# A change to a kernel

A Trainium2 kernel in raw Bass. Each change is traced through the code before it is run; then its result is given, and at the end why.

## The inputs

From the reference program:

~~~python
kernel_name = 'mk_decoder_postln_d1_seqx_r4_3b62a7'
~~~

The reference program's inputs, by name, type and shape:

~~~text
x: float32 [16, 256, 512]
ctx_2048: float32 [16, 256, 512]
L0_attn_Wq: float32 [3, 512, 512]
L0_attn_Wk: float32 [3, 512, 512]
L0_attn_Wv: float32 [3, 512, 512]
L0_attn_fc_w: float32 [512, 512]
L0_attn_fc_b: float32 [512]
L0_xattn_gamma: float32 []
L0_ffn_W_up: float32 [2048, 512]
L0_ffn_W_gate: float32 [2048, 512]
L0_ffn_W_down: float32 [512, 2048]
~~~

## The kernel

This version passes the check below. Parts that the changes do not touch are left out, as marked.

~~~python
from contextlib import ExitStack
import concourse.bass as bass
from concourse import mybir
F32 = mybir.dt.float32
F16 = mybir.dt.float16
ACT = mybir.ActivationFunctionType
ALU = mybir.AluOpType
AXX = mybir.AxisListType.X
RMAX = bass.bass_isa.ReduceOp.max
P = 128
EPS_LN = 1e-5
EPS_Q = 1e-8
class Signal:
    def __init__(self, sem, per, by=1):
        self.sem, self.per, self.by = sem, per, by
    def at(self, batch, count):
        return (batch * self.per + count) * self.by
def decoder_layer(nc, x, xT, ctx_n, ctx_t, wq, wk, wv, fcT, fcb, gamma, wu, wg, wd, out):
    B, N, E = x.shape
    H = wq.shape[0]
    F = wu.shape[1]
    KT = E // P
    MT = N // P
    DH = 32
    XH = N // DH
    HG = P // DH
    FT = F // P
    PAIRS = FT // 2
    assert (E, N, XH, PAIRS, H, MT, KT) == (512, 256, 8, 8, 3, 2, 4)
    TOP = 1024.0
    DOWN = 2.0 ** -14
    WTOP = 4096.0
    QS = 64.0
    KTOP = 4096.0
    MROW = 4096.0
    X2S = 32.0
    HS = 2.0 ** -13
    ESC = 1.0 / (DOWN * TOP ** 3 * E ** 0.5)
    ASC = 1.0 / (DOWN * WTOP * H * TOP ** 2)
    XSC = 1.0 / (QS * KTOP * DH ** 0.5)
    DSC = 1.0 / (HS * X2S * X2S)
    BLOCKS = [("G", 0, 0), ("G", 0, 1), ("G", 1, 0), ("G", 1, 1), ("S", 0, 0), ("G", 2, 0), ("G", 2, 1),
              ("S", 1, 0), ("S", 2, 0)] + [("V", h, m) for h in range(H) for m in range(MT)]
    GV = [j for j, b in enumerate(BLOCKS) if b[0] != "S"]
    SB = [j for j, b in enumerate(BLOCKS) if b[0] == "S"]
    NBLK = len(BLOCKS)
    NGV = len(GV)
    TILES = XH * KT
    GT = TILES // MT
    XT = (12, 14)
# ... lines 51 to 57 left out
    with ExitStack() as ctx:
        def sb(name, shape, dt):
            return ctx.enter_context(nc.sbuf_tensor(name, shape, dt))
        def signal(name, per, by=1):
            return Signal(ctx.enter_context(nc.semaphore(name)), per, by)
        bank = {n: ctx.enter_context(nc.psum_tensor("bank_" + n, [P, 512], F32))
                for n in ("L0", "L1", "S0", "S1", "U", "G", "O", "T")}
        L = [bank["L0"], bank["L1"]]
        S = [bank["S0"], bank["S1"]]
        BANK = ([bank["U"], bank["G"]] + L) * 4
        BANK = BANK[:NBLK] + [L[1], L[0]]
        T16 = bank["T"][:, :].bitcast(F16)
        def s1_tiles(i, j):
            if isinstance(i, int) and i == 1:
                late = NBLK - S1_BLOCKS // 2
                return range(2 * (j - late), 2 * (j - late + 1)) if j >= late else range(0)
            return s1_of[j]
        def s1_banks(t, ffn):
            return S if t < S1_BLOCKS else [S[1]] if ffn else L + [S[1]]
        def s1_bank(t, ffn):
            banks = s1_banks(t, ffn)
            return banks[(t if t < S1_BLOCKS else t - S1_BLOCKS) % len(banks)]
        def s2_banks(ffn):
            return [S[0]] if ffn else [S[0], bank["U"], bank["G"]]
        A = sb("score_matrix", [P, 2, H, KT, E], F16)
        Bm = sb("value_matrix", [P, 2, H, KT, E], F16)
        Wu = sb("ternary_up", [P, KT, F], F16)
        Wg = sb("ternary_gate", [P, KT, F], F16)
        Wd = sb("ternary_down", [P, FT, E], F16)
        stage = sb("stage", [P, 1024], F32)
        xTs = sb("xT_split", [P, 2, KT, N], F16)
        xn = sb("x_rows", [P, MT, E], F32)
        work_a = sb("work_a", [P, 6144], F32)
        work_b = sb("work_b", [P, 6144], F32)
        work_c = sb("work_c", [P, 8192], F32)
        keys_t = sb("ctx_columns", [P, KT, N], F32)
        ksplit = sb("key_split", [P, 2, MT, E], F16)
        Gs = work_a[:, 0:2048].bitcast(F16).rearrange("p (b s k n) -> p b s k n", b=2, s=2, k=KT)
        Vs = work_a[:, 2048:5120].bitcast(F16).rearrange("p (s h m e) -> p s h m e", s=2, h=H, m=MT)
        we = work_a[:, 5120:6144].rearrange("p (b m n) -> p b m n", b=2, m=MT)
        den = work_a[:, 5120:5632]
        x1 = work_b[:, 0:1024].rearrange("p (m e) -> p m e", m=MT)
        hl = work_b[:, 1024:2048].bitcast(F16).rearrange("p (s m e) -> p s m e", s=2, m=MT)
        Qst = work_b[:, 2048:4096].bitcast(F16).rearrange("p (h e) -> p h e", h=XH)
        Kst = work_b[:, 4096:6144].bitcast(F16).rearrange("p (h e) -> p h e", h=XH)
        Pe = work_c[:, 0:2048].rearrange("p (v e) -> p v e", v=HG)
        Pe_too = work_c[:, 6144:8192].rearrange("p (v e) -> p v e", v=HG)
        Psum = work_c[:, 2048:4096].rearrange("p (v e) -> p v e", v=HG)
        x2 = work_c[:, 4096:5120].rearrange("p (m e) -> p m e", m=MT)
        x2T = work_c[:, 5120:6144].bitcast(F16).rearrange("p (s k n) -> p s k n", s=2, k=KT)
        hs = work_c[:, 6144:7168].bitcast(F16).rearrange("p (b s e n) -> p b s e n", b=2, s=2, e=2)
        th = work_c[:, 7168:8192].rearrange("p (b e) -> p b e", b=2)
        ws = sb("weight_split", [P, 2, H, MT, N], F16)
        fcb_b = sb("fcb_b", [P, E], F32)
        gam = sb("gam", [P, 1], F32)
        ones = sb("ones", [P, P], F32)
        id16 = sb("id16", [P, P], F16)
        id32 = sb("id32", [P, P], F32)
        mhalf = sb("mhalf", [P, MT], F32)
        eps = sb("eps", [P, MT], F32)
        nm = sb("neg_max_rows", [GT, MT, 2, P], F16)
        xmx = sb("cross_max", [P, TILES], F32)
        cm = sb("col_max", [P, H, MT], F32)
        nb = sb("exp_bias", [P, H, MT], F32)
        sm = sb("exp_sum", [P, H, MT], F32)
        rs = sb("exp_sum_inv", [P, H, MT], F32)
        r4 = sb("weight_scale", [P, H, MT], F32)
        bst = [sb(f"bn{r}", [P, MT, 6], F32) for r in range(3)]
        mv = [sb(f"mean_var{r}", [P, MT, 2], F32) for r in range(3)]
        ve = [sb(f"var_eps{r}", [P, MT], F32) for r in range(3)]
        rstd = [sb(f"rstd{r}", [P, MT], F32) for r in range(3)]
        sc = sb("scales", [P, 24], F32)
        (am_x, amr_x, inv_x, s_x, sq_x, esc, asc, am_c, amr_c, inv_c, s_c, xsc, c_esc, c_asc, am_w, amr_w,
         inv_w, s_w) = (sc[:, n:n + 1] for n in range(18))
        part = sb("abs_parts", [P, 3, 16], F32)
        tot = sb("abs_total", [P, 3], F32)
        wmax = sb("matrix_max", [P, 2, H], F32)
        mean_w = sb("weight_mean", [P, 3], F32)
        thr = sb("threshold", [P, 3], F32)
        nthr = sb("neg_threshold", [P, 3], F32)
        fsc = sb("ffn_scales", [P, 4], F32)
        half_u, gd, dsc = (fsc[:, n:n + 1] for n in range(3))
        wd_place = Wd[:, :, :].rearrange("p k e -> p (k e)").bitcast(F32)
        ring = [work_a[:, 0:2048], work_a[:, 2048:4096], work_a[:, 4096:6144],
                wd_place[:, 0:2048], wd_place[:, 2048:4096]]
        raw = [Bm[:, :, :, :, :].rearrange("p s h k e -> p (s h k e)").bitcast(F32), work_b[:, :]]
        stg = work_c[:, :].rearrange("p (c f) -> p c f", c=4)
        consts = signal("consts", 0)
        small_ld = signal("small_ld", 0, 16)
        w_ld = [signal(f"w_ld{n}", 0, 16) for n in range(5)]
        ab_mm = signal("ab_mm", 0)
        ab_ev = signal("ab_ev", 0)
        f_ld = [signal(f"f_ld{n}", 0, 16) for n in range(4)]
        f_abs = signal("f_abs", 0)
        f_tot = signal("f_tot", 0)
        f_mm = signal("f_mm", 0)
        prep = signal("prep", 0)
        am_w_rdy = signal("am_w_rdy", 0)
        amr_w_rdy = signal("amr_w_rdy", 0)
        sw_rdy = signal("sw_rdy", 0)
        ab_hi = signal("ab_hi", 0)
        ab_lo = signal("ab_lo", 0)
        quant = signal("quant", 0)
        krow = signal("krow", 0)
        xT_ld = signal("xT_ld", 1, 16)
        am_x_rdy = signal("am_x_rdy", 1)
        amr_x_rdy = signal("amr_x_rdy", 1)
        xs_step = signal("xs_step", 5)
        xT_hi = signal("xT_hi", 1)
        xT_lo = signal("xT_lo", 1)
        xn_ld = signal("xn_ld", 1, 16)
        xb_rdy = signal("xb_rdy", 1)
        l_mm = signal("l_mm", NBLK + MT)
        gv_hi = signal("gv_hi", NGV)
        gv_lo = signal("gv_lo", NGV)
        cmax = signal("cmax", H)
        bias_rdy = signal("bias_rdy", H)
        e_done = signal("e_done", H)
        sum_inv = signal("sum_inv", H)
        wsc_rdy = signal("wsc_rdy", H)
        w_hi = signal("w_hi", H)
        w_lo = signal("w_lo", H)
        y1_rdy = signal("y1_rdy", MT)
        x1_rdy = signal("x1_rdy", 1)
        q_hi = signal("q_hi", 1)
        q_lo = signal("q_lo", 1)
        q_st = [signal(f"q_st{g}", 3 * HG, 16) for g in range(MT)]
        c_ld = signal("c_ld", 1, 16)
        am_c_rdy = signal("am_c_rdy", 1)
        amr_c_rdy = signal("amr_c_rdy", 1)
        cs_step = signal("cs_step", 3)
        k_hi = signal("k_hi", 1)
        k_lo = signal("k_lo", 1)
        k_st = [signal(f"k_st{g}", 3 * HG, 16) for g in range(MT)]
        ct_ld = signal("ct_ld", 1, 16)
        xsc_rdy = signal("xsc_rdy", 1)
        s1_mm = signal("s1_mm", TILES)
        s1_max = signal("s1_max", TILES)
        nt_mm = signal("nt_mm", MT)
        nm_hi = signal("nm_hi", MT)
        nm_lo = signal("nm_lo", MT)
        nm_st = signal("nm_st", 2 * MT, 16)
        s2_mm = signal("s2_mm", TILES)
        s2_exp = signal("s2_exp", TILES)
        p_add = [signal(f"p_add{k}", TILES // 2) for k in range(2)]
        pv_mm = signal("pv_mm", 8)
        den_mm = signal("den_mm", MT)
        den_inv = signal("den_inv", 2 * MT)
        o_read = signal("o_read", MT)
        x1_copy = signal("x1_copy", 1)
        y2_rdy = signal("y2_rdy", MT)
        x2_rdy = signal("x2_rdy", 1)
        x2_hi = signal("x2_hi", 1)
        x2_lo = signal("x2_lo", 1)
        xt_mm = signal("xt_mm", 2)
        xt_ev = signal("xt_ev", 2)
        u_mm = signal("u_mm", PAIRS)
        g_mm = signal("g_mm", PAIRS)
        th_rdy = signal("th_rdy", PAIRS)
        t_rdy = signal("t_rdy", PAIRS)
        p_rdy = signal("p_rdy", PAIRS)
        h_hi = signal("h_hi", PAIRS)
        h_lo = signal("h_lo", PAIRS)
        dn_mm = signal("dn_mm", PAIRS)
        y3_rdy = signal("y3_rdy", MT)
        out_rdy = signal("out_rdy", 1)
        out_st = signal("out_st", 1, 16)
        ln_st = [signal(f"ln_st{r}", MT) for r in range(3)]
        ln_ag = [signal(f"ln_ag{r}", MT) for r in range(3)]
        ln_ve = [signal(f"ln_ve{r}", 1) for r in range(3)]
        ln_rs = [signal(f"ln_rs{r}", 1) for r in range(3)]
        block = ctx.enter_context(nc.Block())
        pause, pause_x, pause_c = (sc[:, n:n + 1] for n in (18, 19, 20))
        def run_stages(eng, stage_of):
            flags = lambda i: (i < B, 1 <= i <= B, 2 <= i <= B + 1, i + 1 < B, i >= 3)
            for i in range(3):
                stage_of(i, *flags(i))
            with eng.Fori(3, B - 1) as i:
                stage_of(i, *flags(3))
            for i in range(B - 1, B + 3):
                stage_of(i, *flags(i))
        def exp_tiles(u, ffn):
            return Pe if ffn or u % 2 == 0 else Pe_too
        def add_tile(eng, ops, b, n, ffn):
            v = n % HG
            tiles = exp_tiles(n // HG, ffn)
            added = p_add[n % 2]
            eng.wait_ge(s2_exp.sem, s2_exp.at(b, n + 1))
            if n % GT < HG:
                if v < 2:
                    eng.wait_ge(den_mm.sem, den_mm.at(b, n // GT))
                ops.tensor_tensor(Psum[:, v, :], tiles[:, v, :], ones[:, 0:1].to_broadcast([P, E]),
                                  ALU.mult).then_inc(added.sem, 1)
            else:
                eng.wait_ge(added.sem, added.at(b, (n - HG) // 2 + 1))
                ops.tensor_tensor(Psum[:, v, :], Psum[:, v, :], tiles[:, v, :], ALU.add).then_inc(added.sem, 1)
        SEQ = [(wq, 0), (wk, 0), (wq, 1), (wk, 1), (wq, 2), (wk, 2), (fcT, None), (wv, 0), (wv, 1), (wv, 2)]
        SLOT = [0, 1, 2, 3, 4, 0, 1, 2, 3, 4]
        LOADS = [1] * 10
        loads_of = lambda n: sum(LOADS[m] for m in range(n + 1) if SLOT[m] == SLOT[n])
        SLOT_READ = {5: KT, 6: KT, 7: 2 * KT, 8: 2 * KT, 9: 3 * KT}
        B_SPLIT = (2, 3, 4)
        F_SUM = (7, 18)
        ring_of = lambda n: ring[SLOT[n]]
        @block.sync
        def _(sp):
            def load_w(n):
                w, h = SEQ[n]
                src = (w[h] if h is not None else w).rearrange("(k p) e -> p k e", p=P)
                if n in SLOT_READ:
                    sp.wait_ge(ab_mm.sem, ab_mm.at(0, SLOT_READ[n]))
                dst = ring_of(n)[:, :].rearrange("p (k e) -> p k e", k=KT)
                for k in range(0, KT, KT // LOADS[n]):
                    rows = slice(k, k + KT // LOADS[n])
                    sp.dma_start(dst[:, rows, :], src[:, rows, :]).then_inc(w_ld[SLOT[n]].sem, 16)
            def load_f(m, c):
                src = [wu, wg, wd][m].rearrange("(k p) f -> p k f", p=P)
                sp.wait_ge(quant.sem, quant.at(0, 4 * (m - 1) + c + 1)) if m else None
                if m < 2:
                    sp.dma_start(stg[:, c, :], src[:, c, :]).then_inc(f_ld[c].sem, 16)
                else:
                    sp.dma_start(stg[:, c, :].rearrange("p (k e) -> p k e", e=E),
                                 src[:, 4 * c:4 * c + 4, :]).then_inc(f_ld[c].sem, 16)
            for n in range(2):
                load_w(n)
            sp.dma_start(stage[:, :].rearrange("p (k n) -> p k n", k=KT),
                         xT[0].rearrange("(k p) n -> p k n", p=P)).then_inc(xT_ld.sem, 16)
            for n in range(2, 4):
                load_w(n)
            for c in range(4):
                load_f(0, c)
            for n in range(4, 10):
                load_w(n)
            sp.dma_start(fcb_b[:, :], fcb.partition_broadcast(P)).then_inc(small_ld.sem, 16)
            sp.dma_start(gam[:, :], gamma.partition_broadcast(P)).then_inc(small_ld.sem, 16)
            for c in range(4):
                load_f(1, c)
            for c in range(4):
                load_f(2, c)
            def stages(i, att, cross, ffn, nxt, last_out):
                b, f = i - 1, i - 2
                if cross:
                    sp.wait_ge(consts.sem, 7)
                    sp.wait_ge(pv_mm.sem, pv_mm.at(b - 1, 8))
                    sp.dma_start(keys_t[:, :, :], ctx_t[b].rearrange("(k p) n -> p k n", p=P)).then_inc(
                        ct_ld.sem, 16)
                if att:
                    sp.wait_ge(consts.sem, 7)
                    sp.wait_ge(xT_lo.sem, xT_lo.at(i, 1))
                    sp.dma_start(stage[:, :].rearrange("p (m e) -> p m e", m=MT),
                                 ctx_n[i].rearrange("(m p) e -> p m e", p=P)).then_inc(c_ld.sem, 16)
                if last_out:
                    sp.wait_ge(consts.sem, 7)
                    sp.wait_ge(out_rdy.sem, out_rdy.at(i - 3, 1))
                    sp.dma_start(out[i - 3].rearrange("(m p) e -> p m e", p=P), x2[:, :, :]).then_inc(
                        out_st.sem, 16)
                if att:
                    sp.wait_ge(consts.sem, 7)
                    sp.wait_ge(x1_copy.sem, x1_copy.at(i - 1, 1))
                    sp.dma_start(xn[:, :, :], x[i].rearrange("(m p) e -> p m e", p=P)).then_inc(xn_ld.sem, 16)
                if nxt:
                    sp.wait_ge(consts.sem, 7)
                    sp.wait_ge(k_lo.sem, k_lo.at(i, 1))
                    sp.dma_start(stage[:, :].rearrange("p (k n) -> p k n", k=KT),
                                 xT[i + 1].rearrange("(k p) n -> p k n", p=P)).then_inc(xT_ld.sem, 16)
                if cross:
                    for grp in range(MT):
                        for s in range(2):
                            rdy = (nm_hi, nm_lo)[s]
                            sp.wait_ge(rdy.sem, rdy.at(b, grp + 1))
                            sp.dma_start(Qst[96 + s:97 + s, HG * grp:HG * (grp + 1), :].rearrange(
                                "p h (t c) -> p (h t) c", c=P), nm[:, grp, s, :]).then_inc(nm_st.sem, 16)
                if att:
                    for grp in range(MT):
                        if cross:
                            sp.wait_ge(s2_mm.sem, s2_mm.at(b, GT * (grp + 1)))
                        for src, dst, order, done, rdy in ((ksplit, Kst, (0, 0, 1), k_st[grp], k_lo),
                                                           (hl, Qst, (0, 1, 0), q_st[grp], q_lo)):
                            sp.wait_ge(rdy.sem, rdy.at(i, 1))
                            for j, s in enumerate(order):
                                for hd in range(HG):
                                    sp.dma_start(dst[32 * j:32 * j + 32, HG * grp + hd, :],
                                                 src[32 * hd:32 * hd + 32, s, grp, :]).then_inc(done.sem, 16)
            run_stages(sp, stages)
            sp.wait_ge(consts.sem, 7)
            sp.wait_ge(out_st.sem, out_st.at(B - 1, 1))
        @block.gpsimd
        def _(pool):
            g = nc.gpsimd
            g.memset(ones[:, :], 1.0).then_inc(consts.sem, 1)
            g.memset(mhalf[:, :], -0.5).then_inc(consts.sem, 1)
            g.memset(eps[:, :], EPS_LN).then_inc(consts.sem, 1)
            g.memset(id16[:, :], 0.0).then_inc(consts.sem, 1)
            g.memset(id32[:, :], 0.0).then_inc(consts.sem, 1)
            pool.wait_ge(consts.sem, consts.at(0, 5))
            for t in (id16, id32):
                g.affine_select(out=t[:, :], in_=t[:, :], compare_op=ALU.not_equal, fill=1.0, base=0,
                                pattern=[[-1, P]], channel_multiplier=1).then_inc(consts.sem, 1)
            def all_max(rdy, done, dst, src, b, k=1):
                pool.wait_ge(rdy.sem, rdy.at(b, k))
                if not isinstance(b, int):
                    g.tensor_tensor(pause_c if rdy is am_c_rdy else pause_x, mhalf[:, 0:1], mhalf[:, 0:1],
                                    ALU.add)
                g.partition_all_reduce(dst, src, P, RMAX).then_inc(done.sem, 1)
            def rstd_of(r, b):
                pool.wait_ge(ln_ag[r].sem, ln_ag[r].at(b, MT))
                g.tensor_tensor(ve[r][:, :], mv[r][:, :, 1], eps[:, :], ALU.add).then_inc(ln_ve[r].sem, 1)
                pool.wait_ge(ln_ve[r].sem, ln_ve[r].at(b, 1))
                g.tensor_tensor(rstd[r][:, :], ve[r][:, :], mhalf[:, :], ALU.pow).then_inc(ln_rs[r].sem, 1)
            all_max(am_x_rdy, amr_x_rdy, amr_x, am_x, 0)
            all_max(am_w_rdy, amr_w_rdy, amr_w, am_w, 0, 1)
            all_max(am_w_rdy, amr_w_rdy, amr_w, am_w, 0, 2)
            pool.wait_ge(ab_lo.sem, ab_lo.at(0, 2 * H))
            g.memset(Kst[96:98, :, :], MROW).then_inc(krow.sem, 1)
            pool.wait_ge(krow.sem, krow.at(0, 1))
            pool.wait_ge(small_ld.sem, small_ld.at(0, 2))
            def stages(i, att, cross, ffn, nxt, last_out):
                b, f = i - 1, i - 2
                if last_out:
                    rstd_of(2, i - 3)
                if ffn:
                    rstd_of(1, f)
                if att:
                    all_max(am_c_rdy, amr_c_rdy, amr_c, am_c, i)
                    pool.wait_ge(xn_ld.sem, xn_ld.at(i, 1))
                    g.tensor_tensor(xn[:, :, :], xn[:, :, :],
                                    fcb_b[:, :].rearrange("p (a e) -> p a e", a=1).to_broadcast([P, MT, E]),
                                    ALU.add).then_inc(xb_rdy.sem, 1)
                if nxt and not cross:
                    all_max(am_x_rdy, amr_x_rdy, amr_x, am_x, i + 1)
                for u in range(8):
                    if u == 2 and att:
                        rstd_of(0, i)
                    if u == 5 and nxt and cross:
                        all_max(am_x_rdy, amr_x_rdy, amr_x, am_x, i + 1)
                    if cross:
                        for v in range(0, HG, 1 if ffn else 2):
                            add_tile(pool, g, b, u * HG + v, ffn)
            run_stages(pool, stages)
        @block.scalar
        def _(act):
            a = nc.scalar
            def split_hi(dst, n, h):
                act.wait_ge(sw_rdy.sem, sw_rdy.at(0, n + 1))
                if n:
                    act.wait_ge(ab_lo.sem, ab_lo.at(0, H))
                a.activation(dst[:, 0, h].rearrange("p k e -> p (k e)"), raw[n][:, h * KT * E:(h + 1) * KT * E],
                             ACT.Copy, scale=s_w).then_inc(ab_hi.sem, 1)
            def xT_split_hi(b):
                act.wait_ge(xs_step.sem, xs_step.at(b, 3))
                a.activation(xTs[:, 0].rearrange("p k n -> p (k n)"), stage[:, :], ACT.Copy,
                             scale=s_x).then_inc(xT_hi.sem, 1)
# ... lines 410 to 417 left out
            def stages(i, att, cross, ffn, nxt, last_out):
                b, f = i - 1, i - 2
                def weight_hi(h):
                    act.wait_ge(wsc_rdy.sem, wsc_rdy.at(i, h + 1))
                    for m in range(MT):
                        last = a.activation(ws[:, 0, h, m, :], we[:, h % 2, m, :], ACT.Copy,
                                            scale=r4[:, h, m:m + 1])
                    last.then_inc(w_hi.sem, 1)
                for j, (kind, h, m) in enumerate(BLOCKS):
                    if isinstance(i, int) and i == 0 and j in B_SPLIT:
                        split_hi(Bm, 1, B_SPLIT.index(j))
                    if att:
# ... lines 430 to 439 left out
                        else:
                            dst = (Gs[:, h % 2, 0, 2 * m:2 * m + 2, :].rearrange("p k n -> p (k n)")
                                   if kind == "G" else Vs[:, 0, h, m, :])
                            a.activation(dst, BANK[j][:, :], ACT.Copy, scale=DOWN).then_inc(gv_hi.sem, 1)
                        if j - 1 in SB:
                            weight_hi(SB.index(j - 1))
                    if ffn and j == 10:
                        act.wait_ge(x2_rdy.sem, x2_rdy.at(f, 1))
                        if cross:
                            for grp in range(MT):
                                act.wait_ge(q_st[grp].sem, q_st[grp].at(b, 3 * HG))
                        a.activation(hl[:, 0].rearrange("p m e -> p (m e)"),
                                     x2[:, :, :].rearrange("p m e -> p (m e)"), ACT.Copy,
                                     scale=X2S).then_inc(x2_hi.sem, 1)
                    if cross and j == 10:
                        act.wait_ge(q_lo.sem, q_lo.at(b, 1))
                        a.activation(x1[:, :, :].rearrange("p m e -> p (m e)"),
                                     xn[:, :, :].rearrange("p m e -> p (m e)"), ACT.Copy).then_inc(x1_copy.sem, 1)
                    if att and j == 11:
                        act.wait_ge(cs_step.sem, cs_step.at(i, 3))
                        for grp in range(MT):
                            act.wait_ge(k_st[grp].sem, k_st[grp].at(i - 1, 3 * HG))
                        a.activation(ksplit[:, 0].rearrange("p m e -> p (m e)"), stage[:, :], ACT.Copy,
                                     scale=s_c).then_inc(k_hi.sem, 1)
                    if ffn and j in XT:
                        s = XT.index(j)
                        act.wait_ge(xt_mm.sem, xt_mm.at(f, s + 1))
                        a.activation(x2T[:, s].rearrange("p k n -> p (k n)"), T16, ACT.Copy).then_inc(
                            xt_ev.sem, 1)
                def exps(u, v):
                    n = u * HG + v
                    act.wait_ge(s2_mm.sem, s2_mm.at(b, n + 1))
                    held = HG if ffn else 2 * HG
                    if n >= held:
                        added = p_add[n % 2]
                        act.wait_ge(added.sem, added.at(b, (n - held) // 2 + 1))
                    banks = s2_banks(ffn)
                    a.activation(exp_tiles(u, ffn)[:, v, :], banks[n % len(banks)][:, :], ACT.Exp, scale=xsc).then_inc(s2_exp.sem, 1)
                def hidden_hi(u):
                    act.wait_ge(p_rdy.sem, p_rdy.at(f, u + 1))
                    a.activation(hs[:, u % 2, 0].rearrange("p e n -> p (e n)"), th[:, u % 2, :],
                                 ACT.Copy).then_inc(h_hi.sem, 1)
                if nxt and not cross:
                    act.wait_ge(l_mm.sem, l_mm.at(i, NBLK))
                    xT_split_hi(i + 1)
                for u in range(8):
                    if cross:
                        if u == 0:
                            act.wait_ge(xsc_rdy.sem, xsc_rdy.at(b, 1))
                        exps(u, 0)
                    if ffn and u:
                        hidden_hi(u - 1)
                    if cross:
                        exps(u, 1)
                    if ffn:
                        act.wait_ge(u_mm.sem, u_mm.at(f, u + 1))
                        a.activation(th[:, u % 2, :], bank["U"][:, :], ACT.Tanh, scale=half_u).then_inc(
                            th_rdy.sem, 1)
                    if cross:
                        exps(u, 2)
                        exps(u, 3)
                    if u == 2 and att:
                        act.wait_ge(x1_rdy.sem, x1_rdy.at(i, 1))
                        if ffn:
                            act.wait_ge(xt_mm.sem, xt_mm.at(f, 2))
                        a.activation(hl[:, 0].rearrange("p m e -> p (m e)"),
                                     xn[:, :, :].rearrange("p m e -> p (m e)"), ACT.Copy,
                                     scale=QS).then_inc(q_hi.sem, 1)
                    if u == 6 and nxt and cross:
                        xT_split_hi(i + 1)
                if ffn:
                    hidden_hi(PAIRS - 1)
            run_stages(act, stages)
        @block.tensor
        def _(pe):
            t_ = nc.tensor
            pe.wait_ge(consts.sem, consts.at(0, 7))
            def abs_sum(m):
                pe.wait_ge(f_tot.sem, f_tot.at(0, m + 1))
                t_.matmul(bank["O"][:, m:m + 1], ones[:, :], tot[:, m:m + 1], start=True,
                          stop=True).then_inc(f_mm.sem, 1)
            for t in range(2 * H * KT):
                h, et = t // KT % H, t % KT
                if t < H * KT:
                    nl, nr = 2 * h, 2 * h + 1
                else:
                    nl, nr = 7 + h, 6
                if et == 0:
                    for n in (nl, nr):
                        pe.wait_ge(w_ld[SLOT[n]].sem, w_ld[SLOT[n]].at(0, loads_of(n)))
                if t >= 4:
                    pe.wait_ge(ab_ev.sem, ab_ev.at(0, t - 3))
                lhs = ring_of(nl).rearrange("p (k e) -> p k e", k=KT)
                rhs = ring_of(nr).rearrange("p (k e) -> p k e", k=KT)
                for k in range(KT):
                    last = t_.matmul(BANK[t % 4][:, :], lhs[:, k, et * P:(et + 1) * P], rhs[:, k, :],
                                     start=(k == 0), stop=(k == KT - 1))
                last.then_inc(ab_mm.sem, 1)
                if t in F_SUM:
                    abs_sum(F_SUM.index(t))
            def split_products(dst, terms, between=None):
                for n, (lhs, rhs) in enumerate(terms):
                    if between and n == len(terms) // 2:
                        between()
                    last = t_.matmul(dst, lhs, rhs, start=(n == 0), stop=(n == len(terms) - 1))
                return last
            PARTS = ((0, 0), (0, 1), (1, 0))
            def stages(i, att, cross, ffn, nxt, last_out):
                b, f = i - 1, i - 2
                def s1(t):
                    h, qt = t // KT, t % KT
                    if t % GT == 0:
                        grp = t // GT
                        pe.wait_ge(q_st[grp].sem, q_st[grp].at(b, 3 * HG))
                        pe.wait_ge(k_st[grp].sem, k_st[grp].at(b, 3 * HG))
                    if t == 0:
                        pe.wait_ge(s2_exp.sem, s2_exp.at(b - 1, TILES))
                        pe.wait_ge(s1_max.sem, s1_max.at(b - 1, TILES))
                    else:
                        turns = len(s1_banks(t, ffn))
                        if t >= turns:
                            pe.wait_ge(s1_max.sem, s1_max.at(b, t + 1 - turns))
                        if t == S1_BLOCKS and att and not ffn:
                            pe.wait_ge(y1_rdy.sem, y1_rdy.at(i, MT))
                    t_.matmul(s1_bank(t, ffn)[:, :], Qst[0:96, h, qt * P:(qt + 1) * P], Kst[0:96, h, :], start=True,
                              stop=True).then_inc(s1_mm.sem, 1)
                def max_rows(grp):
                    pe.wait_ge(s1_max.sem, s1_max.at(b, GT * (grp + 1)))
                    if ffn:
                        pe.wait_ge(xt_ev.sem, xt_ev.at(f, grp + 1))
                    t_.transpose(bank["T"][0:GT, 0:P], xmx[:, GT * grp:GT * (grp + 1)],
                                 id32[:, :]).then_inc(nt_mm.sem, 1)
                def denom(batch, grp):
                    for added in p_add:
                        pe.wait_ge(added.sem, added.at(batch, (grp + 1) * GT // 2))
                    pe.wait_ge(nm_lo.sem, nm_lo.at(batch, MT))
                    for v in range(HG):
                        last = t_.matmul(bank["T"][v * DH:(v + 1) * DH, :], ones[:, 0:DH], Psum[:, v, :],
                                         start=True, stop=True, skip_group_check=True)
                    last.then_inc(den_mm.sem, 1)
                for j, (kind, h, m) in enumerate(BLOCKS):
                    pend = list(s1_tiles(i, j)) if cross else []
                    def s1_next():
                        if pend:
                            s1(pend.pop(0))
                    if att:
                        bk = BANK[j]
                        if j == 0:
                            pe.wait_ge(xT_lo.sem, xT_lo.at(i, 1))
                            if isinstance(i, int) and i == 0:
                                pe.wait_ge(ab_lo.sem, ab_lo.at(0, H))
                                pe.wait_ge(ab_ev.sem, ab_ev.at(0, 2 * H * KT))
                        if kind == "V" and isinstance(i, int) and i == 0:
                            pe.wait_ge(ab_lo.sem, ab_lo.at(0, H + h + 1))
                        if j < 2:
                            if ffn:
                                rdy = (t_rdy, p_rdy)[j]
                                pe.wait_ge(rdy.sem, rdy.at(f - 1, PAIRS))
                        elif j < 4:
                            if ffn:
                                pe.wait_ge(y3_rdy.sem, y3_rdy.at(f - 1, MT))
                            pe.wait_ge(y1_rdy.sem, y1_rdy.at(i - 1, MT))
                        elif (j - 4) in SB:
                            pe.wait_ge(e_done.sem, e_done.at(i, SB.index(j - 4) + 1))
                        else:
                            pe.wait_ge(gv_lo.sem, gv_lo.at(i, GV.index(j - 4) + 1))
                        if kind == "G":
                            for c in range(2):
                                cols = slice((2 * m + c) * P, (2 * m + c + 1) * P)
                                last = split_products(bk[:, c * N:(c + 1) * N], [
                                    (A[:, pl, h, k, cols], xTs[:, pr, k, :]) for pl, pr in PARTS for k in range(KT)])
                                if c == 0:
                                    s1_next()
                        elif kind == "S":
                            pe.wait_ge(gv_lo.sem, gv_lo.at(i, GV.index(BLOCKS.index(("G", h, 1))) + 1))
                            for c in range(MT):
                                last = split_products(bk[:, c * N:(c + 1) * N], [
                                    (xTs[:, pl, k, c * P:(c + 1) * P], Gs[:, h % 2, pr, k, :])
                                    for pl, pr in PARTS for k in range(KT)])
                                if c == 0:
                                    s1_next()
# ... lines 621 to 662 left out
                def s2(u, v):
# ... lines 664 to 673 left out
                    t_.matmul(banks[n % len(banks)][:, :], Kst[0:98, h, lt * P:(lt + 1) * P], Qst[0:98, h, :], start=True,
                              stop=True).then_inc(s2_mm.sem, 1)
                def hidden(u, W, dst, done, free):
                    for e in range(2):
                        v = 2 * (dst is bank["G"]) + e
                        if ffn:
                            if e == 0:
                                pe.wait_ge(free.sem, free.at(f, u))
                            cols = slice((2 * u + e) * P, (2 * u + e + 1) * P)
                        for s in range(2):
                            if ffn:
                                for k in range(KT):
                                    last = t_.matmul(dst[:, e * N:(e + 1) * N], W[:, k, cols], x2T[:, s, k, :],
                                                     start=(s == 0 and k == 0), stop=(s == 1 and k == KT - 1))
                                if e == 1 and s == 1:
# ... lines 689 to 749 left out
        def _(dve):
            v_ = nc.vector
            steps = [0]
            def step(ins):
                steps[0] += 1
                ins.then_inc(prep.sem, 1)
                dve.wait_ge(prep.sem, prep.at(0, steps[0]))
            def x_absmax(b):
                dve.wait_ge(xT_ld.sem, xT_ld.at(b, 1))
                v_.tensor_reduce(am_x, stage[:, :], AXX, ALU.max, apply_absolute_value=True).then_inc(
                    am_x_rdy.sem, 1)
            def x_scales(b):
                dve.wait_ge(amr_x_rdy.sem, amr_x_rdy.at(b, 1))
                v_.tensor_scalar(amr_x, amr_x, 1e-30, None, ALU.max).then_inc(xs_step.sem, 1)
                dve.wait_ge(xs_step.sem, xs_step.at(b, 1))
                v_.reciprocal(inv_x, amr_x).then_inc(xs_step.sem, 1)
                dve.wait_ge(xs_step.sem, xs_step.at(b, 2))
                v_.tensor_scalar(s_x, inv_x, TOP, None, ALU.mult).then_inc(xs_step.sem, 1)
            def x_scales_back():
                v_.scalar_tensor_tensor(esc, amr_x, amr_x, c_esc, ALU.mult, ALU.mult).then_inc(xs_step.sem, 1)
                v_.tensor_tensor(asc, amr_x, c_asc, ALU.mult).then_inc(xs_step.sem, 1)
            def x_lo(b):
                dve.wait_ge(xT_hi.sem, xT_hi.at(b, 1))
                v_.scalar_tensor_tensor(xTs[:, 1].rearrange("p k n -> p (k n)"), stage[:, :], s_x,
                                        xTs[:, 0].rearrange("p k n -> p (k n)"), ALU.mult,
                                        ALU.subtract).then_inc(xT_lo.sem, 1)
            def matrix_part(n, h):
                dve.wait_ge(ab_ev.sem, ab_ev.at(0, (n * H + h + 1) * KT))
                return v_.tensor_reduce(wmax[:, n, h:h + 1], raw[n][:, h * KT * E:(h + 1) * KT * E], AXX, ALU.max,
                                        apply_absolute_value=True)
            def matrix_max(n):
                for h in range(2 * (1 - n), H):
                    last = matrix_part(n, h)
                step(last)
                v_.tensor_reduce(am_w, wmax[:, n, :], AXX, ALU.max).then_inc(am_w_rdy.sem, 1)
            def matrix_scale(n, back, const):
                dve.wait_ge(amr_w_rdy.sem, amr_w_rdy.at(0, n + 1))
                step(v_.tensor_scalar(amr_w, amr_w, 1e-30, None, ALU.max))
                step(v_.reciprocal(inv_w, amr_w))
                step(v_.tensor_scalar(back, amr_w, const, None, ALU.mult))
                v_.tensor_scalar(s_w, inv_w, TOP, None, ALU.mult).then_inc(sw_rdy.sem, 1)
            def matrix_lo(dst, n, h):
                dve.wait_ge(ab_hi.sem, ab_hi.at(0, n * H + h + 1))
                v_.scalar_tensor_tensor(dst[:, 1, h].rearrange("p k e -> p (k e)"),
                                        raw[n][:, h * KT * E:(h + 1) * KT * E], s_w,
                                        dst[:, 0, h].rearrange("p k e -> p (k e)"), ALU.mult,
                                        ALU.subtract).then_inc(ab_lo.sem, 1)
            def abs_part(m, c):
                dve.wait_ge(f_ld[c].sem, f_ld[c].at(0, m + 1))
                return v_.tensor_reduce(part[:, m, 4 * c:4 * c + 4],
                                        stg[:, c, :].rearrange("p (q e) -> p q e", e=E), AXX, ALU.add,
                                        apply_absolute_value=True)
            def abs_total(m):
                v_.tensor_reduce(tot[:, m:m + 1], part[:, m, :], AXX, ALU.add).then_inc(f_tot.sem, 1)
            def threshold(m):
                dve.wait_ge(f_mm.sem, f_mm.at(0, m + 1))
                step(v_.tensor_scalar(mean_w[:, m:m + 1], bank["O"][:, m:m + 1], 1.0 / (E * F), EPS_Q, ALU.mult,
                                      ALU.add))
                step(v_.tensor_scalar(thr[:, m:m + 1], mean_w[:, m:m + 1], 0.5, None, ALU.mult))
                step(v_.tensor_scalar(nthr[:, m:m + 1], mean_w[:, m:m + 1], -0.5, None, ALU.mult))
            def quantize(m, c):
                W = [Wu, Wg, Wd][m]
                dst = W[:, c, :] if m < 2 else W[:, 4 * c:4 * c + 4, :].rearrange("p k e -> p (k e)")
                step(v_.tensor_scalar(dst, stg[:, c, :], nthr[:, m:m + 1], None, ALU.is_lt))
                v_.scalar_tensor_tensor(dst, stg[:, c, :], thr[:, m:m + 1], dst, ALU.is_gt,
                                        ALU.subtract).then_inc(quant.sem, 1)
            def ln_stats(r, b, src, m):
                v_.bn_stats(bst[r][:, m, :], src[:, m, :]).then_inc(ln_st[r].sem, 1)
                if m == MT - 1:
                    dve.wait_ge(ln_st[r].sem, ln_st[r].at(b, MT))
                    v_.memset(pause, 0.0)
                    for n in range(MT):
                        v_.bn_aggr(mv[r][:, n, :], bst[r][:, n, :]).then_inc(ln_ag[r].sem, 1)
            def ln_apply(r, b, dst, src):
                dve.wait_ge(ln_rs[r].sem, ln_rs[r].at(b, 1))
                for m in range(MT):
                    last = v_.tensor_scalar(dst[:, m, :], src[:, m, :], mv[r][:, m, 0:1], rstd[r][:, m:m + 1],
                                            ALU.subtract, ALU.mult)
                return last
# ... lines 829 to 850 left out
            def beside_first(j):
# ... lines 852 to 861 left out
                if j == 13:
                    threshold(2)
                    step(v_.tensor_scalar(half_u, mean_w[:, 0:1], 0.5 / X2S, None, ALU.mult))
                    step(v_.tensor_tensor(gd, mean_w[:, 1:2], mean_w[:, 2:3], ALU.mult))
                    step(v_.tensor_scalar(gd, gd, mean_w[:, 0:1], DSC, ALU.mult, ALU.mult))
            def stages(i, att, cross, ffn, nxt, last_out):
                b, f = i - 1, i - 2
                def weight_scale(h):
                    dve.wait_ge(e_done.sem, e_done.at(i, h + 1))
                    v_.reciprocal(rs[:, h, :], sm[:, h, :]).then_inc(sum_inv.sem, 1)
                    dve.wait_ge(sum_inv.sem, sum_inv.at(i, h + 1))
                    v_.tensor_scalar(r4[:, h, :], rs[:, h, :], WTOP, None, ALU.mult).then_inc(wsc_rdy.sem, 1)
                def weight_lo(h):
                    dve.wait_ge(w_hi.sem, w_hi.at(i, h + 1))
                    for m in range(MT):
                        last = v_.scalar_tensor_tensor(ws[:, 1, h, m, :], we[:, h % 2, m, :], r4[:, h, m:m + 1],
                                                       ws[:, 0, h, m, :], ALU.mult, ALU.subtract)
                    last.then_inc(w_lo.sem, 1)
                def cross_max(t):
                    dve.wait_ge(s1_mm.sem, s1_mm.at(b, t + 1))
                    v_.tensor_reduce(xmx[:, t:t + 1], s1_bank(t, ffn)[:, :], AXX, ALU.max).then_inc(s1_max.sem, 1)
                def neg_max(grp):
                    dve.wait_ge(nt_mm.sem, nt_mm.at(b, grp + 1))
                    dve.wait_ge(nm_st.sem, nm_st.at(b - 1, 2 * MT))
                    v_.tensor_scalar(nm[:, grp, 0, :], bank["T"][0:GT, 0:P], -1.0 / MROW, None,
                                     ALU.mult).then_inc(nm_hi.sem, 1)
                    dve.wait_ge(nm_hi.sem, nm_hi.at(b, grp + 1))
                    v_.scalar_tensor_tensor(nm[:, grp, 1, :], bank["T"][0:GT, 0:P], -1.0 / MROW,
                                            nm[:, grp, 0, :], ALU.mult, ALU.subtract).then_inc(nm_lo.sem, 1)
                def cross_inv(batch, grp, half):
                    cols = slice(half * E // 2, (half + 1) * E // 2)
                    dve.wait_ge(den_mm.sem, den_mm.at(batch, grp + 1))
                    v_.reciprocal(den[:, cols], bank["T"][:, cols]).then_inc(den_inv.sem, 1)
                def cross_out(batch, grp):
                    dve.wait_ge(den_inv.sem, den_inv.at(batch, 2 * (grp + 1)))
                    dve.wait_ge(pv_mm.sem, pv_mm.at(batch, KT * (grp + 1)))
                    v_.tensor_tensor(den, bank["O"][:, :], den, ALU.mult).then_inc(o_read.sem, 1)
                    dve.wait_ge(o_read.sem, o_read.at(batch, grp + 1))
                    if grp == 0:
                        dve.wait_ge(x1_copy.sem, x1_copy.at(batch, 1))
                    v_.scalar_tensor_tensor(x1[:, grp, :], den, gam[:, 0:1], x1[:, grp, :], ALU.mult,
                                            ALU.add).then_inc(y2_rdy.sem, 1)
                for j, (kind, h, m) in enumerate(BLOCKS):
# ... lines 905 to 944 left out
                    if cross and j == 6:
                        dve.wait_ge(s2_exp.sem, s2_exp.at(b - 1, TILES))
                        v_.tensor_scalar(xsc, amr_c, XSC, None, ALU.mult).then_inc(xsc_rdy.sem, 1)
                    if att and j == 8:
                        dve.wait_ge(c_ld.sem, c_ld.at(i, 1))
# ... lines 950 to 954 left out
                    if att and j == 10:
                        dve.wait_ge(amr_c_rdy.sem, amr_c_rdy.at(i, 1))
                        v_.tensor_scalar(amr_c, amr_c, 1e-30, None, ALU.max).then_inc(cs_step.sem, 1)
                        dve.wait_ge(cs_step.sem, cs_step.at(i, 1))
                        v_.reciprocal(inv_c, amr_c).then_inc(cs_step.sem, 1)
                        dve.wait_ge(cs_step.sem, cs_step.at(i, 2))
                        v_.tensor_scalar(s_c, inv_c, KTOP, None, ALU.mult).then_inc(cs_step.sem, 1)
                    if ffn and j == 11:
                        dve.wait_ge(x2_hi.sem, x2_hi.at(f, 1))
# ... lines 964 to 985 left out
                def pair_t(u):
                    dve.wait_ge(th_rdy.sem, th_rdy.at(f, u + 1))
                    v_.scalar_tensor_tensor(th[:, u % 2, :], th[:, u % 2, :], 1.0, bank["U"][:, :], ALU.add,
                                            ALU.mult).then_inc(t_rdy.sem, 1)
                def pair_lo(u):
                    dve.wait_ge(h_hi.sem, h_hi.at(f, u + 1))
                    v_.tensor_tensor(hs[:, u % 2, 1].rearrange("p e n -> p (e n)"), th[:, u % 2, :],
                                     hs[:, u % 2, 0].rearrange("p e n -> p (e n)"),
                                     ALU.subtract).then_inc(h_lo.sem, 1)
                def pair_p(u):
                    dve.wait_ge(g_mm.sem, g_mm.at(f, u + 1))
                    dve.wait_ge(t_rdy.sem, t_rdy.at(f, u + 1))
                    v_.scalar_tensor_tensor(th[:, u % 2, :], th[:, u % 2, :], HS / 2, bank["G"][:, :], ALU.mult,
                                            ALU.mult).then_inc(p_rdy.sem, 1)
                for u in range(8):
                    def maxes(*tiles):
                        if cross and u < S1_SLOTS:
                            for v in tiles:
                                cross_max(S1_BLOCKS + HG * u + v)
# ... lines 1005 to 1054 left out
def kernel(x, ctx_2048, L0_attn_Wq, L0_attn_Wk, L0_attn_Wv, L0_attn_fc_w, L0_attn_fc_b, L0_xattn_gamma,
# ... lines 1056 to 1070 left out
    args = [nc.dram_tensor("in_" + n, a.shape, mybir.dt.from_np(a.dtype), kind="ExternalInput").ap()
            for n, a in arrays.items()]
    result = nc.dram_tensor("result", x.shape, F32, kind="ExternalOutput").ap()
# ... lines 1074 to 1077 left out
~~~

## The check

Each version is built for the chip and then run in the instruction-level simulator with its race detector on. The run must end, and the outputs must be finite and agree with the reference within bounds. A version can fail by a data race, a semaphore race, a deadlock, NaN or inf, wrong values, a read of memory that it has not written, or a refusal by the build. The simulator fills memory that was never written with NaN and refuses most reads of bytes that still belong to an earlier tile.

## Change 1, to the kernel above

~~~diff
--- before.py
+++ after.py
@@ -145,6 +145,7 @@
         consts = signal("consts", 0)
         small_ld = signal("small_ld", 0, 16)
         w_ld = [signal(f"w_ld{n}", 0, 16) for n in range(5)]
+        row_ld = [signal(f"row_ld{k}", 0, 16) for k in range(4)]
         ab_mm = signal("ab_mm", 0)
         ab_ev = signal("ab_ev", 0)
         f_ld = [signal(f"f_ld{n}", 0, 16) for n in range(4)]
@@ -253,8 +254,7 @@
                 ops.tensor_tensor(Psum[:, v, :], Psum[:, v, :], tiles[:, v, :], ALU.add).then_inc(added.sem, 1)
         SEQ = [(wq, 0), (wk, 0), (wq, 1), (wk, 1), (wq, 2), (wk, 2), (fcT, None), (wv, 0), (wv, 1), (wv, 2)]
         SLOT = [0, 1, 2, 3, 4, 0, 1, 2, 3, 4]
-        LOADS = [1] * 10
-        loads_of = lambda n: sum(LOADS[m] for m in range(n + 1) if SLOT[m] == SLOT[n])
+        whole_loads = lambda n: SLOT[2:n + 1].count(SLOT[n])
         SLOT_READ = {5: KT, 6: KT, 7: 2 * KT, 8: 2 * KT, 9: 3 * KT}
         B_SPLIT = (2, 3, 4)
         F_SUM = (7, 18)
@@ -266,10 +266,8 @@
                 src = (w[h] if h is not None else w).rearrange("(k p) e -> p k e", p=P)
                 if n in SLOT_READ:
                     sp.wait_ge(ab_mm.sem, ab_mm.at(0, SLOT_READ[n]))
-                dst = ring_of(n)[:, :].rearrange("p (k e) -> p k e", k=KT)
-                for k in range(0, KT, KT // LOADS[n]):
-                    rows = slice(k, k + KT // LOADS[n])
-                    sp.dma_start(dst[:, rows, :], src[:, rows, :]).then_inc(w_ld[SLOT[n]].sem, 16)
+                sp.dma_start(ring_of(n)[:, :].rearrange("p (k e) -> p k e", k=KT), src).then_inc(
+                    w_ld[SLOT[n]].sem, 16)
             def load_f(m, c):
                 src = [wu, wg, wd][m].rearrange("(k p) f -> p k f", p=P)
                 sp.wait_ge(quant.sem, quant.at(0, 4 * (m - 1) + c + 1)) if m else None
@@ -278,8 +276,10 @@
                 else:
                     sp.dma_start(stg[:, c, :].rearrange("p (k e) -> p k e", e=E),
                                  src[:, 4 * c:4 * c + 4, :]).then_inc(f_ld[c].sem, 16)
-            for n in range(2):
-                load_w(n)
+            for k in range(KT):
+                for n in range(2):
+                    sp.dma_start(ring_of(n)[:, k * E:(k + 1) * E],
+                                 SEQ[n][0][0, k * P:(k + 1) * P, :]).then_inc(row_ld[k].sem, 16)
             sp.dma_start(stage[:, :].rearrange("p (k n) -> p k n", k=KT),
                          xT[0].rearrange("(k p) n -> p k n", p=P)).then_inc(xT_ld.sem, 16)
             for n in range(2, 4):
@@ -524,14 +524,16 @@
                     nl, nr = 2 * h, 2 * h + 1
                 else:
                     nl, nr = 7 + h, 6
-                if et == 0:
+                if t and et == 0:
                     for n in (nl, nr):
-                        pe.wait_ge(w_ld[SLOT[n]].sem, w_ld[SLOT[n]].at(0, loads_of(n)))
+                        pe.wait_ge(w_ld[SLOT[n]].sem, w_ld[SLOT[n]].at(0, whole_loads(n)))
                 if t >= 4:
                     pe.wait_ge(ab_ev.sem, ab_ev.at(0, t - 3))
                 lhs = ring_of(nl).rearrange("p (k e) -> p k e", k=KT)
                 rhs = ring_of(nr).rearrange("p (k e) -> p k e", k=KT)
                 for k in range(KT):
+                    if t == 0:
+                        pe.wait_ge(row_ld[k].sem, row_ld[k].at(0, 2))
                     last = t_.matmul(BANK[t % 4][:, :], lhs[:, k, et * P:(et + 1) * P], rhs[:, k, :],
                                      start=(k == 0), stop=(k == KT - 1))
                 last.then_inc(ab_mm.sem, 1)
~~~

### Trace

1. The hunks in order.
- Hunk 1 adds four semaphores `row_ld0..3`, per 0, by 16.
- Hunk 2 drops `LOADS` and `loads_of`, and adds `whole_loads = lambda n: SLOT[2:n + 1].count(SLOT[n])`.
- Hunk 3 makes `load_w` one DMA per matrix into `ring_of(n)`, incrementing `w_ld[SLOT[n]]` by 16.
- Hunk 4 replaces `load_w(0)` and `load_w(1)` by eight DMAs, for k in 0..3 and n in 0..1, into `ring_of(n)[:, k*E:(k+1)*E]`, on `row_ld[k]`.
- Hunk 5 skips the `w_ld` waits at t = 0, uses `whole_loads` elsewhere, and adds a wait on `row_ld[k]` at value 2*16 before each of the four matmuls of t = 0.

2. Semaphore count and names. `Signal.at(0, 2)` with per 0 and by 16 gives (0*0+2)*16 = 32. Two DMAs increment `row_ld[k]`: n=0 and n=1 at that k, 16 each, total 32. A wait for 32 can be met only when both DMAs have posted all their 16, since no other line increments `row_ld`. The Trainium skill's DMA page warns that two in-flight DMAs sharing a semaphore make an intermediate value ambiguous; here the only awaited value is the full sum, so no partial mix meets it. Closed by `row_ld[k].at(0, 2)` with exactly two increments. Semaphores rise by four. Are there enough of the 256 on the core, of which some are reserved? Summed from the printed list: consts through w_ld 7, ab_mm and ab_ev 2, f_ld 4, f_abs to f_mm 3, prep to krow 8, xT_ld to xb_rdy 8, l_mm to lo of weights 10, y1_rdy to q_lo 4, q_st 2, c_ld to k_lo 6, k_st 2, ct_ld to s1_max 4, nt_mm to nm_st 4, s2_mm to y2_rdy 10, x2_rdy to out_st 17, ln 12. That is about 103, plus 4, under the 256 on the core, of which some are reserved.

3. DMA shapes. `SEQ[0][0]` is `wq`, `SEQ[1][0]` is `wk`, and both have h = 0, so `SEQ[n][0][0, k*P:(k+1)*P, :]` is wq[0] or wk[0], rows kP..kP+127, shape [128, 512]. The destination is `ring_of(n)[:, k*E:(k+1)*E]`. `ring[0]` is `work_a[:, 0:2048]` and `ring[1]` is `work_a[:, 2048:4096]`, both FP32 with 2048 columns, so the slice is [128, 512]. Shapes agree. For k = 3 the columns are 1536:2048, inside the slot. Is the layout the one the matmul reads? The old load used "(k p) e -> p k e" with p=128: row k*128+p goes to [p, k, :], which is column k*512+e. The new DMA writes the same place. Dtype: work_a is F32 and the weights are loaded as before, without a cast; a plain copy on SP is allowed. The integer index on a weight tensor, `w[h]`, is used in the old path as well, and a mixed integer and slice index is ordinary indexing (`Qst[...]` and `xTs[:, 0]` show such forms; the Bass notes show `x_tiled[i, :, :]`). Closed.

4. `whole_loads` by hand. `SLOT = [0,1,2,3,4,0,1,2,3,4]`.
- n=2: SLOT[2:3]=[2], count of 2 is 1. n=3: [2,3], 1. n=4: 1.
- n=5: SLOT[2:6]=[2,3,4,0], count of 0 is 1. n=6: [2,3,4,0,1], count of 1 is 1.
- n=7: [2,3,4,0,1,2], count of 2 is 2. n=8: 2. n=9: 2.
Actual increments on w_ld: slot 0 receives only n=5, because n=0 now goes to row_ld; slot 1 only n=6; slot 2 receives n=2 and n=7; slot 3 n=3 and n=8; slot 4 n=4 and n=9. So targets are 16 for n = 2..6 and 32 for n = 7..9, matching the increments. The calls with n in {0, 1} are skipped by `if t and et == 0`: at t=0, h=0 and nl, nr = 0, 1.

5. Which t reach the waits? H=3, KT=4, loop t in 0..23. et == 0 at t = 0, 4, 8, 12, 16, 20. t=4: h=1, n=2,3, target 16. t=8: h=2, n=4,5, target 16. t=12: h=0, nl=7, nr=6, targets 32 on slot 2 and 16 on slot 1. t=16: nl=8, nr=6. t=20: nl=9, nr=6. Nothing names n=0 or n=1 outside t=0..3.

6. Do t = 1, 2, 3 read landed data? These read rings 0 and 1, all k, with columns of lhs et*P. At t=0 each k waits before its matmul, so after t=0 the tensor queue has passed all four `row_ld` waits at 32. Waits of t=0 are on the same engine stream as the matmuls of t=1..3, and the sequencer handles them in order. Closed by the four waits ahead of `t_.matmul` in t=0. A race detector that follows engine order sees all eight DMAs acquired by the tensor engine.

7. Accumulation across waits. The t=0 group opens with start at k=0 and has waits between matmuls into BANK[0], which is `bank["U"]`. Could another access reach that bank between? The evacuation waits on `ab_mm` (the evacuating lines are left out), whose increment hangs on the last matmul only. `F_SUM` is 7 and 18, and writes bank O. `has_written` bits persist across a wait, so the partial sum is kept. Closed by `last.then_inc(ab_mm.sem, 1)` after k=3.

8. Slot reuse. n=5 writes slot 0 after `ab_mm >= KT = 4`, which is after t=3, the last reader of slots 0 and 1. n=6 likewise. The write of n=5 must also follow the four n=0 row DMAs into the same bytes. Is the SP queue ordered against its own earlier DMAs? Issue order does not give completion order, but SP waits `ab_mm >= 4`, which follows PE's waits of all `row_ld` at 32, so the eight writes landed. Order is transitive through PE. n=7: slot 2, waits `ab_mm >= 8`, after t=7, whose t=4 waited w_ld[2] at 16. So no two increments of w_ld[2] are in flight together. n=9: 12, after t=11, which read slot 4. Closed.

9. Deadlock. SP issues in order: eight row DMAs, the xT load, n=2,3, f loads of m=0, n=4, then n=5 blocks on `ab_mm >= 4`. PE needs for t=0..3 only the row DMAs plus `consts`. At t=4 it needs w_ld[2], w_ld[3] and `ab_ev >= 1`; both are issued before the block. At t=8 it needs n=5, issued once ab_mm is 4. No cycle is new. n = 6 is needed at t=12 and waits 4. The `quant` waits come later, unaltered.

10. Other users of dropped names. `LOADS` and `loads_of` appear printed only in `load_w` and the tensor loop, both replaced. Left-out lines of other blocks could mention `loads_of` or w_ld[0]; nothing printed does, and those for weight loading are printed. `load_w` closure names `dst` and `rows` were local. `KT` and `E` in the SP block come from the enclosing function. `row_ld` length 4 equals KT.

11. Other readers of ring bytes: work_a serves Gs, Vs and we only after the weight products, through the `ab_ev` wait at 24. At t=0 the DMA destination has no earlier user, as before.

12. Weighing. The riskiest new access is the t=0 matmul read of `ring[0]` and `ring[1]` chunk k, closed by `pe.wait_ge(row_ld[k].sem, row_ld[k].at(0, 2))`; the riskiest count is `whole_loads(5)`, which comes to 1 against one increment. No fault is found, and the same values reach the same bytes. The forecast is a pass.

Verdict before the run: it passes the check (chance of passing: 95 in 100).

### Result

The version passed the check.

## Why change 1 passed

A near version failed with a semaphore race:

~~~text
SemaphoreRace: PE (I-2375) waits for semaphore $102 w_ld0 >= 16, which can be met by SP (I-52) (incremented it to 16) and also by SP (I-58) (incremented it to 64): on hardware the wait may pass after either.
~~~

From that version to this one (the hunks that bear on the fault; one other is left out):

~~~diff
--- before.py
+++ after.py
@@ -146,4 +146,5 @@
         small_ld = signal("small_ld", 0, 16)
         w_ld = [signal(f"w_ld{n}", 0, 16) for n in range(5)]
+        row_ld = [signal(f"row_ld{k}", 0, 16) for k in range(4)]
         ab_mm = signal("ab_mm", 0)
         ab_ev = signal("ab_ev", 0)
@@ -254,6 +255,5 @@
         SEQ = [(wq, 0), (wk, 0), (wq, 1), (wk, 1), (wq, 2), (wk, 2), (fcT, None), (wv, 0), (wv, 1), (wv, 2)]
         SLOT = [0, 1, 2, 3, 4, 0, 1, 2, 3, 4]
-        LOADS = [KT, KT] + [1] * 8
-        loads_before = lambda n: sum(LOADS[m] for m in range(n) if SLOT[m] == SLOT[n])
+        whole_loads = lambda n: SLOT[2:n + 1].count(SLOT[n])
         SLOT_READ = {5: KT, 6: KT, 7: 2 * KT, 8: 2 * KT, 9: 3 * KT}
         B_SPLIT = (2, 3, 4)
@@ -262,13 +262,11 @@
         @block.sync
         def _(sp):
-            def load_w(n, pieces=None):
+            def load_w(n):
                 w, h = SEQ[n]
                 src = (w[h] if h is not None else w).rearrange("(k p) e -> p k e", p=P)
                 if n in SLOT_READ:
                     sp.wait_ge(ab_mm.sem, ab_mm.at(0, SLOT_READ[n]))
-                dst = ring_of(n)[:, :].rearrange("p (k e) -> p k e", k=KT)
-                for k in pieces or range(LOADS[n]):
-                    rows = slice(k * KT // LOADS[n], (k + 1) * KT // LOADS[n])
-                    sp.dma_start(dst[:, rows, :], src[:, rows, :]).then_inc(w_ld[SLOT[n]].sem, 16)
+                sp.dma_start(ring_of(n)[:, :].rearrange("p (k e) -> p k e", k=KT), src).then_inc(
+                    w_ld[SLOT[n]].sem, 16)
             def load_f(m, c):
                 src = [wu, wg, wd][m].rearrange("(k p) f -> p k f", p=P)
@@ -280,6 +278,7 @@
                                  src[:, 4 * c:4 * c + 4, :]).then_inc(f_ld[c].sem, 16)
             for k in range(KT):
-                load_w(0, [k])
-                load_w(1, [k])
+                for n in range(2):
+                    sp.dma_start(ring_of(n)[:, k * E:(k + 1) * E],
+                                 SEQ[n][0][0, k * P:(k + 1) * P, :]).then_inc(row_ld[k].sem, 16)
             sp.dma_start(stage[:, :].rearrange("p (k n) -> p k n", k=KT),
                          xT[0].rearrange("(k p) n -> p k n", p=P)).then_inc(xT_ld.sem, 16)
@@ -531,7 +533,6 @@
                 rhs = ring_of(nr).rearrange("p (k e) -> p k e", k=KT)
                 for k in range(KT):
-                    for n in (nl, nr):
-                        if et == 0 and k < LOADS[n]:
-                            pe.wait_ge(w_ld[SLOT[n]].sem, w_ld[SLOT[n]].at(0, loads_before(n) + k + 1))
+                    if t == 0:
+                        pe.wait_ge(row_ld[k].sem, row_ld[k].at(0, 2))
                     last = t_.matmul(BANK[t % 4][:, :], lhs[:, k, et * P:(et + 1) * P], rhs[:, k, :],
                                      start=(k == 0), stop=(k == KT - 1))
~~~

The riskiest spot is the first product, whose first three matmuls can now start before all of both weights have landed. `pe.wait_ge(row_ld[k].sem, row_ld[k].at(0, 2))` keeps it right. Each `row_ld[k]` gets two increments of 16, one per matrix, and the wait is for 32, the whole sum. Either DMA may finish first, but only both together meet it.

The near version sent its four row chunks of one matrix to `w_ld[SLOT[n]]` and waited `loads_before(n) + k + 1`, that is 16, 32, 48, 64. The message says `w_ld0 >= 16` can be met by I-52 (to 16) and also by I-58 (to 64). These are likely the k = 0 and k = 3 chunks of slot 0, with matrix 1's chunks between them. A late chunk's increments can satisfy the wait for an early one.

The rule comes from the message. The Trainium skill's DMA page supports it: DMAs are not FIFO per issuing engine, and two in flight on one semaphore blur an intermediate value. Stale weights from the near version on a chip: not run.

`w_ld` in the passing version has one whole-matrix DMA in flight per slot. The second, in slots 2 to 4, is issued only after `ab_mm` shows that the first was consumed.

The trace in hindsight. The forecast was right. Step 2 decided it: two increments of 16 against a wait for the full 32, named there as the case where "no partial mix meets it". Step 8 rightly added that n=7 cannot share `w_ld[2]` with an in-flight n=2.

Step 2 is false in its count: "x2_rdy to out_st 17" is 16, so "about 103" is 102, and 106 with the four new ones. That is one fewer than counted, so nothing changes.

The counts of `whole_loads` in step 4 and the chunk layout in step 3 recount correctly. The run settles the doubts on the mixed-index source, the waits inside the accumulation group and the dropped `loads_of`. Step 7's evacuation and step 10's other users rested partly on left-out lines.

To carry over. When a load is cut into pieces that are consumed one by one, check that every wait counts each increment of its semaphore that is ordered neither after the wait nor after the increments that the wait counts; a partial sum over several DMAs with no order between them does not name the piece that landed.
